# A change to a kernel

A Trainium2 kernel in raw Bass for eight cores. Each change is traced through the code before it is run; then its result is given, and at the end why.

## The inputs

The reference program's inputs, by name, type and shape, before any split over the cores:

~~~text
L0_attn_x: float32 [8, 2048, 1024]
L0_attn_W_in: float32 [1024, 3072]
L0_attn_b_in: float32 [3072]
L0_attn_k0: float32 [1, 1024, 128]
L0_attn_k1: float32 [1, 1024, 128]
L0_attn_gamma: float32 [1024]
L0_attn_beta: float32 [1024]
L0_attn_W_out: float32 [1024, 1024]
L0_attn_b_out: float32 [1024]
L0_ffn_enc_W: float32 [1024, 2048]
L0_ffn_enc_b: float32 [2048]
L0_ffn_s2c_W: float32 [2048, 64]
L0_ffn_s2c_b: float32 [64]
L0_ffn_rW1: float32 [64, 64]
L0_ffn_rb1: float32 [64]
L0_ffn_rW2: float32 [64, 8]
L0_ffn_rb2: float32 [8]
L0_ffn_We1: float32 [8, 64, 1024]
L0_ffn_be1: float32 [8, 1024]
L0_ffn_We2: float32 [8, 1024, 64]
L0_ffn_be2: float32 [8, 64]
L0_ffn_c2s_W: float32 [64, 2048]
L0_ffn_c2s_b: float32 [2048]
L0_ffn_dec_W: float32 [2048, 1024]
L0_ffn_dec_b: float32 [1024]
L0_ffn_ln_g: float32 [1024]
L0_ffn_ln_b: float32 [1024]
~~~

## The kernel

This version passes the check below. Parts that the changes do not touch are left out, as marked.

~~~python
import math
import numpy as np
import concourse.bass as bass
import concourse.mybir as mybir
from concourse.bass_utils import run_bass_kernel_spmd
F32 = mybir.dt.float32
BF16 = mybir.dt.bfloat16
Alu = mybir.AluOpType
Act = mybir.ActivationFunctionType
AX = mybir.AxisListType.X
D = 1024
CH = 128
TQ = 512
NTQ = TQ // CH
class Ticks:
    def __init__(self, nc, known):
        self.nc, self.known = nc, known
        self.sems, self.count, self.value = {}, {}, {}
    def sem(self, name):
        if name not in self.sems:
            self.sems[name] = self.nc.alloc_semaphore(name)
        return self.sems[name]
    def _up(self, by, name, key):
        self.count[name] = self.count.get(name, 0) + by
        assert (name, key) not in self.value, (name, key)
        self.value[name, key] = self.count[name]
        return self.sem(name), by
    def up(self, name, *key):
        return self._up(1, name, key)
    def dma(self, name, *key):
        return self._up(16, name, key)
    def at(self, name, *key):
        if self.known is None:
            return self.sem(name), 1
        return self.sem(name), self.known[name, key]
    def all(self, name):
        return self.sem(name), 1 if self.known is None else self.known[name, "all"]
    def table(self):
        out = dict(self.value)
        for name, n in self.count.items():
            out[name, "all"] = n
        return out
def make_consts():
# ... lines 44 to 46 left out
    F = np.stack([np.cos(ang), np.sin(ang)])
    G = np.stack([np.cos(ang).T, np.sin(ang).T]) / 128.0
# ... lines 49 to 55 left out
SHAPES = [
# ... lines 57 to 70 left out
WEIGHTS = [n for n, _ in SHAPES]
BANK_OF = {1: 0, 6: 0, 7: 0, 4: 0, 2: 1, 5: 2, 3: 2}
OPENS = (1, 2, 5)
T_OF = {4: 3, 5: 0, 6: 1, 7: 2}
B_OF = {1: (0, 0), 2: (1, 0), 3: (1, 1)}
READ_BEFORE = {6: "a", 7: "b", 4: "c", 3: "C22"}
LATE = (2, 3, 0, 1)
NR = 7
K1 = 1024
EPS = 1e-5
def in_turn(n):
    out = [(0, 1)]
    for g in range(n):
        out += [(g, 2), (g, 6), (g, 5), (g, 7)]
        if g + 1 < n:
            out.append((g + 1, 1))
        out += [(g, 4), (g, 3)]
    return out
def side_by_side():
    return [(g, p) for p in (1, 2, 6, 5, 7, 4, 3) for g in range(2)]
def out_order():
    return [(g, p) for p in (1, 5, 2, 6, 7, 4, 3) for g in range(2)]
def enc_order():
    out = [(0, 1), (0, 2), (1, 1), (1, 2), (0, 6), (0, 5), (0, 7), (1, 6), (0, 4), (0, 3), (1, 5), (1, 7)]
    return out + [(2, 1), (1, 4), (1, 3)] + in_turn(4)[15:]
def plain_slots():
    return [(i, s, j, th) for i in range(3) for s in range(2) for j in range(2) for th in range(2)]
PROJ = ("v", "x1", "x2")
SPIKES, SPIKE_SLOT = [], []
# ... lines 100 to 103 left out
QUADS = {}
# ... lines 105 to 133 left out
def _build(T, known):
    NQ = T // TQ
    nc = bass.Bass("TRN2", target_bir_lowering=False)
    ticks = Ticks(nc, known)
    up, dma, at, every = ticks.up, ticks.dma, ticks.at, ticks.all
    dx = nc.dram_tensor("x", [T, D], F32, kind="ExternalInput").ap()
    dy = nc.dram_tensor("y", [T, D], F32, kind="ExternalOutput").ap()
    dw = {n: nc.dram_tensor(n, s, F32, kind="ExternalInput").ap() for n, s in SHAPES}
    dcF = nc.dram_tensor("cF", [2, 128, 128], F32, kind="ExternalInput").ap()
    dcG = nc.dram_tensor("cG", [2, 128, 128], F32, kind="ExternalInput").ap()
    dcI = nc.dram_tensor("cI", [128, 128], F32, kind="ExternalInput").ap()
    dcJ = nc.dram_tensor("cJ", [128, 128], F32, kind="ExternalInput").ap()
    tw = nc.dram_tensor("tw", [4 * len(QUADS), 128, K1], F32, kind="Internal").ap()
    zcar = nc.dram_tensor("zcar", [4, 128, 2, 512], F32, kind="Internal").ap()
    gdram = nc.dram_tensor("gdram", [2, 8, 512], F32, kind="Internal").ap()
    def sb(name, p, cols):
        return nc.alloc_sbuf_tensor(name, [p, cols], F32).ap()
# ... lines 151 to 165 left out
    s_half = sb("s_half", 128, 4)
# ... lines 167 to 173 left out
    s_gA = sb("s_gA", 128, 8)
    s_bA = sb("s_bA", 128, 8)
# ... lines 176 to 179 left out
    pb = [nc.alloc_psum_tensor("pb%d" % i, [128, 512], F32).ap() for i in range(8)]
    F_R, F_I, G_R, G_I, IDENT, JOIN = (s_cons[:, i * 128:(i + 1) * 128] for i in range(6))
    CHUNKS = chunk_order(NQ)
    SLOT = {key: n for n, key in enumerate(CHUNKS)}
    A_OF = {1: 0, 2: 1, 3: 6, 4: 3, 5: 4, 6: 5, 7: 2}
    A5_OF = {1: 0, 2: 1, 3: 1, 4: 3, 5: 4, 6: 0, 7: 2}
    OUT_OF = {1: 2, 2: 3, 3: 3, 4: 1, 5: 4, 6: 2, 7: 0}
    def operand(kind, pr):
        if kind in PROJ:
            return s_m[:, A_OF[pr] * 1024:][:, 0:1024]
        if kind == "enc":
            return s_r2[:, A_OF[pr] * 1024:][:, 0:1024]
        if kind == "out":
            return s_r2[:, OUT_OF[pr] * 1024:][:, 0:1024]
        return s_m[:, A5_OF[pr] * 2048:][:, 0:2048]
    def blk(buf, n, size=1024):
        return buf[:, n * size:(n + 1) * size]
    def v_of(h):
        return s_m[:, 7168:9216] if h == 0 else s_u[:, 2048:4096]
    def x1_of(h):
        return s_m[:, 9216:11264] if h == 0 else s_u[:, 0:2048]
    s_small = s_m[:, 10240:11264]
    def utile(t):
        return s_u[:, t * D:(t + 1) * D]
    def xs(n):
        return s_cv[:, n * 1024:(n + 1) * 1024]
    s_lng, s_lnb, s_decb = xs(2), xs(3), xs(4)
    def cvset(u, m):
        return s_cv[:, (u % 3) * 2048 + m * 512:][:, 0:512]
    def part(bank):
        return bank[:, :].rearrange("p (t c) -> p t c", c=256)
    def tmp(bset, n):
        return s_abc[:, bset * 1536 + n * 512:][:, 0:512]
    def dst(kind, g, th, s):
        if kind == "x2":
            return blk(s_r2, 2 * th + g)[:, s * 512:(s + 1) * 512].rearrange("p (t c) -> p t c", c=256)
        if kind in ("v", "x1"):
            buf = (v_of if kind == "v" else x1_of)(g).rearrange("p (t d) -> p t d", d=512)
            return buf[:, 2 * th:2 * th + 2, s * 256:(s + 1) * 256]
        buf = s_u.rearrange("p (t d) -> p t d", d=D)
        if kind == "out":
            th = 1 - th
        return buf[:, 2 * th:2 * th + 2, g * 512 + s * 256:][:, :, 0:256]
    def bias(kind, g, th, s):
        if kind == "x2":
            return s_b2[:, 4 * g + 2 * s:4 * g + 2 * s + 2].unsqueeze(2).broadcast_to([128, 2, 256])
        if kind in ("v", "x1"):
            col = (0 if kind == "v" else 512) + s * 256
            return s_bias[:, col:col + 256].unsqueeze(1).broadcast_to([128, 2, 256])
        if kind == "out":
            return dst(kind, g, th, s)
        return s_decb[:, g * 512 + s * 256:][:, 0:256].unsqueeze(1).broadcast_to([128, 2, 256])
    def weights(kind):
        if kind in PROJ:
            return dw["L0_attn_W_in"][:, PROJ.index(kind) * D:(PROJ.index(kind) + 1) * D], 1024
        if kind == "out":
            return dw["L0_attn_W_out"], 1024
        if kind == "enc":
            return dw["L0_ffn_enc_W"], 1024
        return dw["L0_ffn_dec_W"], 2048
    def quarter(kind, g, i, j, sub):
        w, k = weights(kind)
        r = i * (k // 2) + sub * 512
        c = g * 512 + j * 256
        return w[r:r + 512, c:c + 256].rearrange("(kc p) m -> p kc m", p=128)
    def as_chunk(ap):
        return ap.rearrange("p (kc m) -> p kc m", m=256)
    def stat(name, t):
        o = (("ln12", "ln3", "ln4", "ln5", "ln6").index(name) * 4 + t) * 24
        return lambda lo, hi: s_st[:, o + lo:o + hi]
    def ksp(cj, part_, h):
        return s_ksp[:, cj * 2048 + part_ * 1024 + h * 512:][:, 0:512]
# ... lines 252 to 255 left out
    MHALF, ZERO = s_half[:, 0:2], s_half[:, 2:3]
    def home(n):
        if n >= 6:
            return [utile(t) for t in range(NTQ)]
        return [blk(s_hb, i) for i in range(3)] + [s_g]
    def staging(m):
        return s_m[:, 4096 + m * 1024:][:, 0:1024] if m < 3 else blk(s_r2, 6)
    SUMMED = [("out", g, 0) for g in range(2)] + [("enc", g, 0) for g in range(4)]
    SUMMED += [("dec", g, j) for g in range(2) for j in range(2)]
    def blocks_in(eng, n):
        kind, g, sub = SUMMED[n]
        for m, (i, j) in enumerate(((0, 0), (0, 1), (1, 0), (1, 1))):
            eng.dma_start(as_chunk(home(n)[m]), quarter(kind, g, i, j, sub)).then_inc(*dma("tw_in", n, m))
    def sums_out(eng, n):
        b11, b12, b21, b22 = home(n)
        quad = QUADS[SUMMED[n]]
        eng.wait_ge(*at("qsum", n))
        for m, src in enumerate((b11, b22, b12, b21)):
            eng.dma_start(tw[4 * quad + m], src).then_inc(*dma("tw_out%d" % quad, m))
    def c2s_bank(f, n, e):
        return 3 * (n % 2) + e if f + 1 == NQ else 6 + e
    def after_slot(n):
        out = []
        for j in range(NTQ):
            for name, at_ in (("st5", 6 * j + 4), ("ap5", 6 * j + 5), ("st6", 6 * j + 7), ("ap6", 6 * j + 8),
                              ("out", 6 * j + 9)):
                if at_ == n:
                    out.append((name, LATE[j]))
            for name, at_ in (("st12", 6 * j + 1), ("ap12", 6 * j + 2), ("turn0", 6 * j + 3), ("turn1", 6 * j + 4)):
                if at_ == n:
                    out.append((name, j))
        return out
    def per_e(a):
        return a.unsqueeze(2).broadcast_to([128, 4, 8])
    def sync_program(sp):
        def load(key):
            n = SLOT[key]
            kind, s, g, pr, sub = key
            if n >= NR:
                old = CHUNKS[n - NR]
                if old[0] in ("we1", "we2"):
                    sp.wait_ge(*at(old[0], old[1], 8 * old[2] + 7))
                elif old[0] == "dec":
                    sp.wait_ge(*at("mm", *old[:4], old[4]))
                elif old[0] in PROJ and old[1] == 0:
                    sp.wait_ge(*at("mm", old[0], 0, old[2], old[3], 1))
                    sp.wait_ge(*at("tw", old[0], old[2]))
                else:
                    sp.wait_ge(*at("mm", *old[:4], 0))
            buf, sem = s_ring[n % NR], dma("ring%d" % (n % NR), *key)
            if kind == "we1":
                sp.dma_start(buf[:, :], dw["L0_ffn_We1"][2 * g:2 * g + 2].rearrange("e k h -> (e k) h")).then_inc(*sem)
            elif kind == "we2":
                sp.dma_start(buf.rearrange("p (e hc m) -> p e hc m", e=2, m=64),
                             dw["L0_ffn_We2"][2 * g:2 * g + 2].rearrange("e (hc p) m -> p e hc m", p=128)
                             ).then_inc(*sem)
            elif kind in PROJ and s == 0:
                sp.dma_start(as_chunk(buf), quarter(kind, g, pr[0], pr[1], 0)).then_inc(*sem)
            elif pr in B_OF:
                sp.dma_start(as_chunk(buf), quarter(kind, g, *B_OF[pr], sub)).then_inc(*sem)
            else:
                if s == (1 if kind in PROJ else 0):
                    sp.wait_ge(*every("tw_out%d" % QUADS[kind, g, sub]))
                sp.dma_start(buf[:, :], tw[4 * QUADS[kind, g, sub] + T_OF[pr]]).then_inc(*sem)
        def rows(q, t):
            return dx[q * TQ + t * 128:q * TQ + (t + 1) * 128, :]
        def carry_in(a, h, cj):
            sp.wait_ge(*at("spill%d%d" % (h, cj), a - 1))
            if cj == 0:
                if h == 0 and a >= 2:
                    sp.wait_ge(*at("ev", "dec", a - 2, 1, "C12"))
                if h == 1:
                    sp.wait_ge(*at("inv", a, 0, 5))
                    sp.wait_ge(*at("w", a, 0, 6))
                to = s_cv[:, 4096:6144].rearrange("p (m c) -> p m c", c=512)[:, 0:3:2, :]
            else:
                to = s_abc[:, 1536:2560].rearrange("p (m c) -> p m c", c=512)
            sp.dma_start(to, zcar[2 * h + cj]).then_inc(*dma("carry%d%d" % (h, cj), a))
        def bias_in(a, h):
            if a or h:
                sp.wait_ge(*(at("ev", "x1", a, 0, "C12" if a else "C22") if h else at("bout", a - 1, 3)))
            for i in range(2):
                col = i * D + h * 512
                sp.dma_start(s_bias[:, i * 512:(i + 1) * 512],
                             dw["L0_attn_b_in"][col:col + 512].unsqueeze(0).broadcast_to([128, 512])
                             ).then_inc(*dma("bias%d" % i, a, h))
        def gates_in(f, pair):
            if pair == 0:
                sp.wait_ge(*at("gdram", f))
            if pair >= 2:
                sp.wait_ge(*at("o_ev", f, pair - 2))
            elif f:
                sp.wait_ge(*at("o_ev", f - 1, pair + 2))
            else:
                sp.wait_ge(*every("tw_out%d" % QUADS["enc", 3, 0]))
            for e in range(2):
                row = gdram[f % 2, 2 * pair + e:2 * pair + e + 1, :].broadcast_to([64, 512])
                sp.dma_start(s_g[64 * e:64 * e + 64, (pair % 2) * 512:(pair % 2 + 1) * 512], row
                             ).then_inc(*dma("gates%d" % (pair % 2), f, pair, e))
        sp.dma_start(IDENT, dcI[:, :]).then_inc(*dma("ident"))
        for t in range(NTQ):
            sp.dma_start(utile(t), rows(0, t)).then_inc(*dma("x%d" % t, 0))
        for p in range(-1, NQ):
            f, a = p, p + 1
            if f >= 0:
                for i, (g, pr) in enumerate(enc_order()):
                    if a < NQ and i in (1, 3, 14, 20):
# ... lines 363 to 365 left out
                        else:
                            sp.wait_ge(*at("tp_xf", f, t, 7))
                        sp.dma_start(xs(t % 2), rows(a, t)).then_inc(*dma("x%d" % t, a))
                    if f == 0 and i in (6, 14, 21):
                        n = (6, 14, 21).index(i)
                        if n:
                            sp.wait_ge(*every("tw_out%d" % QUADS[SUMMED[5 + n]]))
                        else:
                            sp.wait_ge(*at("app", "ln4", 0, 3))
                            for t in range(NTQ):
                                sp.wait_ge(*at("x1out%d" % t, 0))
# ... lines 377 to 420 left out
            if f >= 0:
# ... lines 422 to 425 left out
                sp.dma_start(s_small[0:64, :], dw["L0_ffn_c2s_W"][:, 0:1024]
                             ).then_inc(*dma("c2sw", f, 0))
                sp.dma_start(s_small[64:128, :], dw["L0_ffn_c2s_W"][:, 1024:2048]
                             ).then_inc(*dma("c2sw", f, 1))
            if a < NQ:
                for i, (g, pr) in enumerate(out_order()):
                    if i == 3:
                        sp.wait_ge(*at("ev", "x1", a, 1, "C12" if a else "C22"))
                        sp.dma_start(s_bias[:, :], dw["L0_attn_b_out"].unsqueeze(0).broadcast_to([128, 1024])
                                     ).then_inc(*dma("bo", a))
                        sp.wait_ge(*at("fwd", a, 1, 3))
                        for t in range(2, 4):
# ... lines 438 to 476 left out
    def tensor_program(pe):
# ... lines 478 to 528 left out
        def turn_xn(a, t, half):
            src = utile(t) if a == 0 else xs(t % 2)
            bank = pb[6 + half] if a == 0 else pb[7]
            if half == 0:
                pe.wait_ge(*at("app", "xn", a, t))
            if a == 0 and t:
                pe.wait_ge(*at("xn_dv" if half else "xn_at", a, t - 1, 4 * half + 3))
            elif a and half:
                pe.wait_ge(*at("xn_at", a, t, 3))
            elif a and t:
                pe.wait_ge(*at("xn_at", a, t - 1, 7))
            for k in range(4):
                kc = 4 * half + k
                pe.transpose(bank[:, k * 128:(k + 1) * 128], src[:, kc * 128:(kc + 1) * 128], IDENT
                             ).then_inc(*up("tp_xn", a, t, kc))
        def turn_xf(a, t):
            for half in range(2):
                if half == 0:
                    pe.wait_ge(*at("app", "ln4", a, t))
                if t:
                    pe.wait_ge(*at("xf_at", a, t - 1, half))
                for k in range(4):
                    kc = 4 * half + k
                    pe.transpose(pb[6 + half][:, k * 128:(k + 1) * 128], xs(t)[:, kc * 128:(kc + 1) * 128], IDENT
                                 ).then_inc(*up("tp_xf", a, t, kc))
        def s2c(f, g, th, s):
            buf = blk(s_hb, SPIKES.index((g, th, s)) % 6, 512)
            pe.wait_ge(*at("sig", f, g, th, s))
            for c in range(2):
                n = g * 4 + 2 * s + c
                mm = pe.matmul(pb[6][64 * c:64 * c + 64, th * 256:(th + 1) * 256],
                               s_small[:, n * 64:(n + 1) * 64], buf[:, c * 256:(c + 1) * 256],
                               start=(g, th, s) == SPIKES[0], stop=(g, th, s) == SPIKES[-1],
                               tile_position=(0, 64 * c), skip_group_check=True)
            if (g, th, s) == SPIKES[-1]:
                mm.then_inc(*up("s2c", f))
            else:
                mm.then_inc(*up("s2c_part", f, g, th, s))
        def join(f):
            pe.wait_ge(*at("part", f))
            pe.matmul(pb[7][:, :], JOIN, s_tmp[:, :], start=True, stop=True).then_inc(*up("join", f))
        def hidden(f):
            pe.wait_ge(*at("cont", f))
            pe.matmul(pb[6][0:64, :], s_rw1[:, :], s_cont[0:64, :], start=True, stop=True).then_inc(*up("rw1", f))
        def logits(f):
            pe.wait_ge(*at("tanh", f))
            for t in range(NTQ):
                mm = pe.matmul(pb[7][:, t * 8:(t + 1) * 8], s_of[0:64, t * 128:(t + 1) * 128], s_rw2[:, :],
                               start=True, stop=True, skip_group_check=True)
            mm.then_inc(*up("rw2", f))
        def turn_gates(f):
            pe.wait_ge(*at("chosen", f))
            for t in range(NTQ):
                mm = pe.transpose(pb[6][0:8, t * 128:(t + 1) * 128], s_gt[:, t * 8:(t + 1) * 8], IDENT)
            mm.then_inc(*up("gates_tp", f))
        def forward(a, h, u):
# ... lines 585 to 598 left out
            pe.matmul(pb[4][:, :], F_R, src, start=True, stop=True)
            pe.matmul(pb[5][:, :], F_I, src, start=True, stop=True).then_inc(*up("fwd", a, h, u))
        def inverse(a, h, u):
            cj, i = u // 4, u % 4
# ... lines 603 to 609 left out
            if cj == 0:
                pe.matmul(pb[7][:, :], G_R, wr, start=True, stop=False)
                pe.matmul(pb[7][:, :], G_I, wi, start=False, stop=True).then_inc(*up("inv", a, h, u))
            else:
                for c in range(4):
# ... lines 615 to 619 left out
        def first_layer(f, n):
            pair, hc = n // 8, n % 8
            c = SLOT["we1", f, pair, 0, 0]
            if hc == 0:
                pe.wait_ge(*at("ring%d" % (c % NR), *CHUNKS[c]))
            if n >= 2:
                pe.wait_ge(*at("relu", f, n - 2))
            for e in range(2):
                mm = pe.matmul(pb[2 * (n % 2) + e][:, :], s_ring[c % NR][64 * e:64 * e + 64, hc * 128:(hc + 1) * 128],
                               s_cont[64 * e:64 * e + 64, :], start=True, stop=True, tile_position=(64 * e, 0))
            mm.then_inc(*up("we1", f, n))
        def second_layer(f, n):
            pair, hc = n // 8, n % 8
            c = SLOT["we2", f, pair, 0, 0]
            if hc == 0:
                pe.wait_ge(*at("ring%d" % (c % NR), *CHUNKS[c]))
                if pair:
                    pe.wait_ge(*at("o_ev", f, pair - 1))
            pe.wait_ge(*at("relu", f, n))
            for e in range(2):
# ... lines 640 to 643 left out
        def join_of(f):
            pe.wait_ge(*at("of", f, 3))
            pe.matmul(pb[6][:, :], JOIN, s_of[:, :], start=True, stop=True).then_inc(*up("join_of", f))
        def c2s(f, n):
            if n == 0:
# ... lines 649 to 660 left out
        def turn_taps(cj):
            if cj == 0:
                pe.wait_ge(*every("setup"))
            for c in range(8):
                mm = pe.transpose(pb[4 + 2 * cj + c // 4][:, (c % 4) * 128:(c % 4 + 1) * 128],
                                  s_cv[:, cj * 1024 + c * 128:cj * 1024 + (c + 1) * 128], IDENT)
                if c % 4 == 3:
                    mm.then_inc(*up("taps_tp", cj, c // 4))
        def spectra(cj, half):
            pe.wait_ge(*at("taps_ev", 1, 1))
            if cj or half:
                pe.wait_ge(*at("kev", cj - (half == 0), 1 - half, 1))
            rhs = s_cv[:, 2048 + cj * 1024 + half * 512:][:, 0:512]
            pe.matmul(pb[4][:, :], F_R, rhs, start=True, stop=True)
            pe.matmul(pb[5][:, :], F_I, rhs, start=True, stop=True).then_inc(*up("kfwd", cj, half))
        pe.wait_ge(*at("ident"))
        for t in range(2):
            turn_xn(0, t, 0)
            turn_xn(0, t, 1)
        for p in range(-1, NQ):
            f, a = p, p + 1
            if f >= 0:
                ready = 0
                for n, (g, pr) in enumerate(enc_order()):
# ... lines 685 to 692 left out
                            waits = (at("sig", f, g - 2, 1, 0), at("ev", *before, "C11"), at("ev", *before, "C12"))
                    elif g == 0 and pr in (6, 5, 7, 3):
                        waits = (at("xfS", f, {6: "S2", 5: "S1", 7: "S3", 3: "S4"}[pr]),)
                    product("enc", f, g, pr, g % 2, *waits)
                    if n == 0:
                        pe.wait_ge(*at("s2cw", f))
                        pe.wait_ge(*every("setup2"))
                    if f == 0 and n in (1, 2):
                        turn_xf(0, n + 1)
                    if n == 3:
                        pe.wait_ge(*at("xf_at", f, 3, 1))
                    if n >= 3:
                        while ready < len(SPIKES) and SPIKE_SLOT[ready] + 2 <= n:
                            s2c(f, *SPIKES[ready])
                            ready += 1
                    for what, t in after_slot(n):
                        if a < NQ and what in ("turn0", "turn1"):
                            turn_xn(a, t, int(what[4]))
                tail = SPIKES[ready:]
            for h in range(2):
                if a == 0:
                    for n, (i, s, j, th) in enumerate(plain_slots()):
                        if n < 4 and h == 0:
                            pe.wait_ge(*at("xn_dv" if j else "xn_at", 0, 2 * th + 1, 4 * j + 3))
                        if j == 0 and th == 0 and (h or n >= 8):
                            ib, sb_ = divmod((i * 2 + s - 2) % 6, 2)
                            pe.wait_ge(*at("ev", PROJ[ib], 0, h if n >= 8 else 0, ("C21", "C22")[sb_]))
                        plain(i, h, s, j, th)
# ... lines 721 to 848 left out
    def vector_program(dv):
        def evict(kind, s, g, step):
            bset = PROJ.index(kind) % 2 if kind in PROJ else g % 2
            sub = 1 if kind == "dec" else 0
            X, Y, Z = (part(pb[3 * bset + i]) for i in range(3))
# ... lines 854 to 868 left out
        def evict_enc(f, g, step):
            bset = g % 2
            kept = tmp(bset, {"C11": 0, "C12": 1, "C22": 2}[step])
            bank = pb[3 * bset + (1 if step == "C11" else 2)]
            dv.wait_ge(*at("aev", "enc", f, g, {"C11": "a", "C12": "b", "C22": "c"}[step]))
            dv.wait_ge(*at("mm", "enc", f, g, {"C11": 2, "C12": 3, "C22": 7}[step], 0))
            dv.tensor_tensor(kept, kept, bank[:, :], Alu.add).then_inc(*up("ev", "enc", f, g, step))
        def evict_plain(i, h, s, th):
            kind = PROJ[i]
            dv.wait_ge(*at("mm", kind, 0, h, (1, s), th))
            dv.tensor_tensor(dst(kind, h, th, s), part(pb[2 * s + th]), bias(kind, h, th, s), Alu.add
                             ).then_inc(*up("ev", kind, 0, h, ("C11", "C12", "C21", "C22")[2 * th + s]))
        def stats(name, s, t, src):
            st = stat(name, t)
            dv.bn_stats(st(0, 6), src[:, 0:512])
            dv.bn_stats(st(6, 12), src[:, 512:1024])
            dv.drain()
            dv.bn_aggr(st(12, 14), st(0, 12))
            dv.drain()
            if name == "ln12":
                dv.tensor_scalar(st(15, 16), st(13, 14), 1.0 + EPS, EPS * EPS, Alu.mult, Alu.add)
            dv.tensor_scalar(st(14, 15), st(13, 14), EPS, None, Alu.add)
            dv.tensor_scalar(st(20, 21), st(12, 13), -1.0, None, Alu.mult).then_inc(*up("st_" + name, s, t))
# ... lines 892 to 915 left out
        def taps_turned(cj, half):
            dv.wait_ge(*at("taps_tp", cj, half))
            dv.tensor_copy(s_cv[:, 2048 + cj * 1024 + half * 512:][:, 0:512], pb[4 + 2 * cj + half][:, :]
                           ).then_inc(*up("taps_ev", cj, half))
        def spectra(cj, half):
            dv.wait_ge(*at("kfwd", cj, half))
            for part_ in range(2):
                dv.tensor_copy(ksp(cj, part_, half), pb[4 + part_][:, :]).then_inc(*up("kev", cj, half, part_))
# ... lines 924 to 941 left out
        def gate(a, h, u):
            cj, i = u // 4, u % 4
            dv.wait_ge(*at("inv", a, h, u))
            dv.drain()
            if cj == 0:
                x1 = x1_of(h)[:, i * 512:(i + 1) * 512]
                dv.tensor_tensor(x1, pb[7][:, :], x1, Alu.mult).then_inc(*up("gate", a, h, u))
            else:
                x2 = blk(s_r2, 2 * (i // 2) + h).rearrange("p (c q) -> p c q", q=256)
                x2 = x2[:, :, (i % 2) * 128:(i % 2 + 1) * 128]
                dv.tensor_tensor(x2, pb[7].rearrange("p (c t) -> p c t", t=128), x2, Alu.mult
                                 ).then_inc(*up("gate", a, h, u))
        def weigh(f, pair):
            dv.wait_ge(*at("we2", f, 8 * pair + 7))
            dv.wait_ge(*at("gates%d" % (pair % 2), f, pair, 1))
            gates = s_g[:, (pair % 2) * 512:(pair % 2 + 1) * 512]
            to = s_of if pair == 0 else s_tmp
            dv.drain()
            dv.scalar_tensor_tensor(to[:, :], pb[6][:, :], s_be2[:, pair:pair + 1], gates, Alu.add, Alu.mult
                                    ).then_inc(*up("o_ev", f, pair))
            if pair:
                dv.drain()
                dv.tensor_tensor(s_of[:, :], s_of[:, :], s_tmp[:, :], Alu.add).then_inc(*up("of", f, pair))
        def route(f):
            dv.wait_ge(*at("rw2", f))
            dv.tensor_tensor(lg3, pb[7][:, 0:32].rearrange("p (t e) -> p t e", e=8),
                             s_rb2.unsqueeze(1).broadcast_to([128, 4, 8]), Alu.add)
            dv.drain()
            dv.tensor_reduce(M1, lg3, AX, Alu.max)
            dv.drain()
            dv.tensor_tensor(lg3, lg3, per_e(M1), Alu.subtract).then_inc(*up("shifted", f))
# ... lines 973 to 989 left out
        def sums(buf, size, name, key, which, blocks):
            for m in which:
                to, left, right, op = blocks[m]
                dv.drain()
                dv.tensor_tensor(blk(buf, to, size), blk(buf, left, size), blk(buf, right, size), op
                                 ).then_inc(*up(name, key, m))
        SEVEN = {"S1": (4, 2, 3, Alu.add), "S2": (5, 4, 0, Alu.subtract), "S3": (2, 0, 2, Alu.subtract),
                 "S4": (6, 1, 5, Alu.subtract)}
        FIVE = {"S1": (4, 0, 1, Alu.add), "S3": (0, 2, 0, Alu.subtract), "S2": (2, 4, 2, Alu.subtract),
                "S4": (3, 3, 2, Alu.subtract)}
        STEPS = {1: ("a",), 2: ("C11",), 6: ("b",), 5: (), 7: ("c", "C22"), 4: ("C21",), 3: ("C12",)}
        def residual(a, t):
            dv.wait_ge(*at("app", "ln3", a, t))
            dv.wait_ge(*at("xr%d" % t, a))
            dv.tensor_tensor(utile(t), utile(t), xs(t), Alu.add).then_inc(*up("res1", a, t))
            dv.drain()
            stats("ln4", a, t, utile(t))
# ... lines 1007 to 1019 left out
        def last_affine(t):
            f, st, u = NQ - 1, stat("ln5", t), utile(t)
            dv.wait_ge(*at("rs_ln5", f, t))
            dv.wait_ge(*at("lngb", f - 1, 1))
            dv.scalar_tensor_tensor(u, u, st(20, 21), s_lng, Alu.add, Alu.mult)
            dv.drain()
            dv.scalar_tensor_tensor(u, u, st(16, 17), s_lnb, Alu.mult, Alu.add)
            dv.drain()
            stats("ln6", f, t, u)
        def last_norm(t):
            f, st = NQ - 1, stat("ln6", t)
            dv.wait_ge(*at("rs_ln6", f, t))
            dv.tensor_scalar(utile(t), utile(t), st(20, 21), st(16, 17), Alu.add, Alu.mult
                             ).then_inc(*up("last", t))
        for t in range(NTQ):
            dv.wait_ge(*at("x%d" % t, 0))
            stats("ln12", 0, t, utile(t))
        dv.wait_ge(*at("gb", 1))
        for t in range(NTQ):
            to = blk(s_m, 2 * (t // 2) + 1)
            dv.wait_ge(*at("tp_xn", 0, t, 7))
            for kc in range(4, 8):
                dv.tensor_scalar(to[:, (kc - 4) * 256 + (t % 2) * 128:][:, 0:128],
                                 pb[7][:, (kc - 4) * 128:(kc - 3) * 128], s_gA[:, kc:kc + 1], s_bA[:, kc:kc + 1],
                                 Alu.mult, Alu.add).then_inc(*up("xn_dv", 0, t, kc))
        for p in range(-1, NQ):
            f, a = p, p + 1
            if f >= 0:
                for n, (g, pr) in enumerate(enc_order()):
                    for step in STEPS[pr]:
                        if step in ("C11", "C22", "C12"):
                            evict_enc(f, g, step)
                    for what, t in after_slot(n):
                        if f >= 1 and what == "st5":
                            dv.wait_ge(*at("sigd", f - 1, t))
                            stats("ln5", f - 1, t, utile(t))
                        if f >= 1 and what == "st6":
                            dv.wait_ge(*at("aff", f - 1, t))
                            stats("ln6", f - 1, t, utile(t))
                        if a < NQ and what == "st12":
                            dv.wait_ge(*at("x%d" % t, a))
                            stats("ln12", a, t, xs(t % 2))
                    if a < NQ and n == 24:
                        dv.wait_ge(*at("xn_at", a, 3, 7))
                        if f == 0:
# ... lines 1065 to 1069 left out
            for h in range(2):
                if a < NQ:
                    for i in range(2):
                        dv.wait_ge(*at("bias%d" % i, a, h))
                if a == 0:
                    if h == 1:
# ... lines 1076 to 1161 left out
                            stats("ln3", a, t, utile(t))
# ... lines 1163 to 1168 left out
                    stats("ln3", a, t, utile(t))
# ... lines 1170 to 1172 left out
            if f >= 0:
                dv.wait_ge(*at("decb", f if a < NQ else f - 1))
                for n, (g, pr) in enumerate(side_by_side()):
                    if n == 2:
                        for t in (0, 1):
                            if a < NQ:
                                dv.wait_ge(*at("x1out%d" % t, a))
                                dv.wait_ge(*at("app", "ln4", a, t))
                            else:
                                dv.wait_ge(*at("yout%d" % t, f - 1))
                    if n == 8:
                        for t in (2, 3):
                            if a < NQ:
                                dv.wait_ge(*at("x1out%d" % t, a))
                                dv.wait_ge(*at("app", "ln4", a, t))
                            else:
                                dv.wait_ge(*at("yout%d" % t, f - 1))
# ... lines 1190 to 1226 left out
    def scalar_program(ac):
        def normed(name, s, t, to, src, n=0):
            st = stat(name, t)
            ac.wait_ge(*at("rs_" + name, s, t))
            return ac.activation(to, src, Act.Identity, bias=st(18 + n, 19 + n), scale=st(16 + n, 17 + n))
        def xn_turned(a, t, half):
            for k in range(4):
                kc = 4 * half + k
                bank = pb[6 + half] if a == 0 else pb[7]
                to = blk(s_m, 2 * (t // 2) + half)[:, k * 256 + (t % 2) * 128:][:, 0:128]
                ac.wait_ge(*at("tp_xn", a, t, 4 * half + 3))
                ac.activation(to, bank[:, k * 128:(k + 1) * 128], Act.Identity, bias=s_bA[:, kc:kc + 1],
                              scale=s_gA[:, kc:kc + 1]).then_inc(*up("xn_at", a, t, kc))
        def xf_turned(a, t):
            for half in range(2):
                to = blk(s_r2, 2 * (t // 2) + half).rearrange("p (c q) -> p c q", q=256)
                to = to[:, :, (t % 2) * 128:(t % 2 + 1) * 128]
                ac.wait_ge(*at("tp_xf", a, t, 4 * half + 3))
                ac.copy(to, pb[6 + half].rearrange("p (c t) -> p c t", t=128)).then_inc(*up("xf_at", a, t, half))
        def kept_enc(f, g, step):
            n = {"a": 0, "b": 1, "c": 2}[step]
            ac.wait_ge(*at("mm", "enc", f, g, {"a": 1, "b": 6, "c": 7}[step], 0))
            ac.copy(tmp(g % 2, n), pb[3 * (g % 2)][:, :]).then_inc(*up("aev", "enc", f, g, step))
        def spikes(f, g, th, s):
            n = SPIKES.index((g, th, s))
            buf = blk(s_hb, n % 6, 512)
            if th == 1 and s == 0:
                ac.wait_ge(*at("mm", "enc", f, g, 4, 0))
                src = pb[3 * (g % 2)]
            else:
                ac.wait_ge(*at("ev", "enc", f, g, {(0, 0): "C11", (1, 1): "C22", (0, 1): "C12"}[th, s]))
                src = tmp(g % 2, {(0, 0): 0, (1, 1): 2, (0, 1): 1}[th, s])
            if n >= 6:
                ac.wait_ge(*at("s2c_part", f, *SPIKES[n - 6]))
            for c in range(2):
                m = 4 * g + 2 * s + c
                act = ac.activation(buf[:, c * 256:(c + 1) * 256], src[:, c * 256:(c + 1) * 256], Act.Sigmoid,
                                    bias=s_encb[:, m:m + 1])
            act.then_inc(*up("sig", f, g, th, s))
        def relu(f, n):
            pair, hc = n // 8, n % 8
            ac.wait_ge(*at("we1", f, n))
            if n >= 3:
                ac.wait_ge(*at("we2", f, n - 3))
            for e in range(2):
                m = (2 * pair + e) * 8 + hc
                act = ac.activation(blk(s_hb, (n % 3) * 2 + e, 512), pb[2 * (n % 2) + e][:, :], Act.Relu,
                                    bias=s_be1[:, m:m + 1])
            act.then_inc(*up("relu", f, n))
        def spikes_c2s(f, n):
            ac.wait_ge(*at("c2s_mm", f, n))
            to = s_m[:, 0:8192].rearrange("p (th kh q) -> p th kh q", th=2, kh=2)
            for e in range(2):
                ac.activation(to[:, :, e, n * 256:(n + 1) * 256], part(pb[c2s_bank(f, n, e)]), Act.Sigmoid,
                              bias=s_c2sb[:, 8 * e + n:8 * e + n + 1]).then_inc(*up("c2s", f, 2 * n + e))
        def rows(q, t):
            return dy[q * TQ + t * 128:q * TQ + (t + 1) * 128, :]
        def store_x1(a, t):
            ac.wait_ge(*at("res1", a, t))
            ac.dma_start(rows(a, t), utile(t)).then_inc(*dma("x1out%d" % t, a))
        def z_of(a, t):
            ac.wait_ge(*at("z%d" % t, a))
            normed("ln12", a, t, utile(t), utile(t)).then_inc(*up("app", "z", a, t))
        def sigmoid_dec(f, t):
            ac.wait_ge(*at("ev", "dec", f, 1, "C21" if t >= 2 else "C12"))
            ac.activation(utile(t), utile(t), Act.Sigmoid, bias=ZERO).then_inc(*up("sigd", f, t))
        def route(f):
            ac.wait_ge(*at("rw1", f))
            ac.activation(s_of[0:64, :], pb[6][0:64, :], Act.Tanh, bias=s_rb1[:, 0:1]).then_inc(*up("tanh", f))
            ac.wait_ge(*at("shifted", f))
            ac.activation(s_gt[:, 32:64], s_gt[:, 0:32], Act.Exp, bias=ZERO).then_inc(*up("exp", f))
        def content(f):
            ac.wait_ge(*at("s2c", f))
            ac.copy(s_tmp[:, :], pb[6][:, :]).then_inc(*up("part", f))
            ac.wait_ge(*at("join", f))
            ac.activation(s_cont[:, :], pb[7][:, :], Act.Identity, bias=s_s2cb[:, 0:1]).then_inc(*up("cont", f))
        def proj_sums_out(i, h):
            quad = QUADS[PROJ[i], h, 0]
            ac.wait_ge(*at("tw", PROJ[i], h))
            for m in range(4):
                ac.dma_start(tw[4 * quad + m], staging(m)).then_inc(*dma("tw_out%d" % quad, m))
        def blocks_when_free(n):
            ac.wait_ge(*every("tw_out%d" % QUADS[SUMMED[n - 1]]))
            blocks_in(ac, n)
        def gates_out(f):
            ac.wait_ge(*at("gates_ev", f))
            ac.dma_start(gdram[f % 2], s_tmp[0:8, :]).then_inc(*dma("gdram", f))
        def load(dst_, src, sem):
            ac.dma_start(dst_, src).then_inc(*dma(sem, dst_.tensor.name, dst_.offset))
        ac.wait_ge(*at("memset"))
        for t in range(NTQ):
            normed("ln12", 0, t, utile(t), utile(t), 1).then_inc(*up("app", "xn", 0, t))
            if t == 0:
                ac.wait_ge(*at("gb", 1))
            xn_turned(0, t, 0)
        load(s_cons[:, 0:256].rearrange("p (s b) -> p s b", b=128), dcF.rearrange("s p b -> p s b"), "setup")
        for cj, k in enumerate(("L0_attn_k0", "L0_attn_k1")):
            load(s_cv[:, cj * 1024:(cj + 1) * 1024].rearrange("p (c t) -> p c t", t=128),
                 dw[k][0].rearrange("(c p) t -> p c t", p=128), "setup")
        load(s_cons[:, 256:512].rearrange("p (s b) -> p s b", b=128), dcG.rearrange("s p b -> p s b"), "setup")
        load(s_cons[:, 640:768], dcJ[:, :], "setup")
        for p in range(-1, NQ):
            f, a = p, p + 1
            if f >= 0:
                for n, (g, pr) in enumerate(enc_order()):
                    if f == 0 and n == 0:
                        ac.wait_ge(*every("setup2"))
                        ac.wait_ge(*every("tw_out%d" % QUADS[SUMMED[5]]))
                    if pr == 1:
                        kept_enc(f, g, "a")
                    if pr == 2:
                        spikes(f, g, 0, 0)
                    if pr == 6:
                        kept_enc(f, g, "b")
                    if pr == 7:
                        kept_enc(f, g, "c")
                        spikes(f, g, 1, 1)
                    if pr == 4:
                        spikes(f, g, 1, 0)
                    if pr == 3:
                        spikes(f, g, 0, 1)
                    for what, t in after_slot(n):
                        if f >= 1 and what == "st5":
                            sigmoid_dec(f - 1, t)
                        if f >= 1 and what == "ap5":
                            normed("ln5", f - 1, t, utile(t), utile(t)).then_inc(*up("app", "ln5", f - 1, t))
                        if f >= 1 and what == "ap6":
                            normed("ln6", f - 1, t, utile(t), utile(t)).then_inc(*up("app", "ln6", f - 1, t))
                        if a < NQ and what == "ap12":
                            normed("ln12", a, t, xs(t % 2), xs(t % 2), 1).then_inc(*up("app", "xn", a, t))
                        if a < NQ and what in ("turn0", "turn1"):
                            xn_turned(a, t, int(what[4]))
            for h in range(2):
                if a == 0 and h == 0:
# ... lines 1361 to 1392 left out
                sums_out(ac, 5)
            if f >= 0:
                ac.wait_ge(*at("join_of", f))
                ac.copy(s_tmp[:, :], pb[6][:, :]).then_inc(*up("of2", f))
                for n in range(8):
                    spikes_c2s(f, n)
            if a < NQ:
                for t in ((0, 1) if a == 0 else range(NTQ)):
                    normed("ln3", a, t, utile(t), utile(t)).then_inc(*up("app", "ln3", a, t))
                for t in (0, 1):
                    store_x1(a, t)
                    normed("ln4", a, t, xs(t), utile(t)).then_inc(*up("app", "ln4", a, t))
                if a == 0:
                    for t in (2, 3):
                        normed("ln3", a, t, utile(t), utile(t)).then_inc(*up("app", "ln3", a, t))
                    for t in (0, 1):
                        xf_turned(a, t)
                for t in (2, 3):
                    store_x1(a, t)
                    normed("ln4", a, t, xs(t), utile(t)).then_inc(*up("app", "ln4", a, t))
                for t in ((2, 3) if a == 0 else range(NTQ)):
                    xf_turned(a, t)
        f = NQ - 1
        def sigmoid_part(t, q, lo, hi, *done):
            ac.wait_ge(*at("ev", "dec", f, *done))
            u = utile(t)[:, lo:hi]
            ac.activation(u, u, Act.Sigmoid, bias=ZERO).then_inc(*up("sigq", f, t, q))
        for t in (2, 3):
            sigmoid_dec(f, t)
# ... lines 1422 to 1427 left out
    def gpsimd_program(gp):
# ... lines 1429 to 1441 left out
        def power(name, s, t):
            st = stat(name, t)
            k = 2 if name == "ln12" else 1
            gp.wait_ge(*at("st_" + name, s, t))
            gp.tensor_tensor(st(16, 16 + k), st(14, 14 + k), MHALF[:, 0:k], Alu.pow)
            gp.drain()
            gp.tensor_tensor(st(18, 18 + k), st(16, 16 + k), st(20, 21).broadcast_to([128, k]), Alu.mult
                             ).then_inc(*up("rs_" + name, s, t))
        def combine(a, h, u):
# ... lines 1451 to 1469 left out
            if i == 3 and a + 1 < NQ:
                z = blk(s_cv, u % 3, 2048).rearrange("p (m c) -> p m c", c=512)[:, 0:3:2, :]
                gp.dma_start(zcar[2 * h + cj], z).then_inc(*dma("spill%d%d" % (h, cj), a))
        def add_bout(a, t):
            gp.wait_ge(*at("app", "z", a, t))
            gp.wait_ge(*at("bo", a))
            gp.tensor_tensor(utile(t), utile(t), s_bias[:, :], Alu.add).then_inc(*up("bout", a, t))
        def affine(f, t):
            fl = f if f + 1 < NQ else f - 1
            gp.wait_ge(*at("app", "ln5", f, t))
            gp.wait_ge(*at("lngb", fl, 1))
            gp.tensor_tensor(utile(t), utile(t), s_lng, Alu.mult)
            gp.drain()
            gp.tensor_tensor(utile(t), utile(t), s_lnb, Alu.add).then_inc(*up("aff", f, t))
        def last_power(name, t):
            st = stat(name, t)
            gp.wait_ge(*at("st_" + name, NQ - 1, t))
            gp.tensor_tensor(st(16, 17), st(14, 15), MHALF[:, 0:1], Alu.pow).then_inc(*up("rs_" + name, NQ - 1, t))
        def store_y(f, t):
            gp.wait_ge(*(at("app", "ln6", f, t) if f + 1 < NQ else at("last", t)))
            gp.wait_ge(*at("x1out%d" % t, f))
            gp.dma_start(dy[f * TQ + t * 128:f * TQ + (t + 1) * 128, :], utile(t), accum_op=Alu.add
                         ).then_inc(*dma("yout%d" % t, f))
        def sum_dec(f, m):
            to, left, right, op = {"S1": (4, 2, 3, Alu.add), "S3": (2, 0, 2, Alu.subtract),
                                   "S2": (0, 4, 0, Alu.subtract), "S4": (1, 1, 0, Alu.subtract)}[m]
            gp.drain()
            for half in range(2):
                to_, left_, right_ = (blk(s_m, x, 2048)[:, half * 1024:(half + 1) * 1024] for x in (to, left, right))
                sum_ = gp.tensor_tensor(to_, left_, right_, op)
            sum_.then_inc(*up("dS", f, m))
        def load(dst_, src):
            gp.dma_start(dst_, src, allow_slow_non_contiguous=True).then_inc(*dma("setup2", dst_.tensor.name, dst_.offset))
        gp.memset(MHALF, -0.5)
        gp.memset(ZERO, 0.0).then_inc(*up("memset"))
        gp.drain()
        for i, (to, name) in enumerate(((s_gA, "L0_attn_gamma"), (s_bA, "L0_attn_beta"))):
            gp.dma_start(to[:, :], dw[name].rearrange("(kc p) -> p kc", p=128), allow_slow_non_contiguous=True
                         ).then_inc(*dma("gb", i))
        for t in range(NTQ):
            power("ln12", 0, t)
        load(s_b2[:, :], dw["L0_attn_b_in"][2048:3072].rearrange("(c p) -> p c", p=128))
        load(s_encb[:, :], dw["L0_ffn_enc_b"].rearrange("(mc p) -> p mc", p=128))
        load(s_c2sb[:, :], dw["L0_ffn_c2s_b"].rearrange("(mc p) -> p mc", p=128))
        load(s_be1[:, :], dw["L0_ffn_be1"].rearrange("e (mc p) -> p e mc", p=128))
        load(s_rw1[:, :], dw["L0_ffn_rW1"][:, :])
        load(s_rw2[:, :], dw["L0_ffn_rW2"][:, :])
        load(s_rb1[:, :], dw["L0_ffn_rb1"].unsqueeze(1))
        load(s_rb2[:, :], dw["L0_ffn_rb2"].unsqueeze(0).broadcast_to([128, 8]))
        for e in range(2):
            load(s_be2[64 * e:64 * e + 64, :], dw["L0_ffn_be2"].rearrange("(pair e) m -> e m pair", e=2)[e])
# ... lines 1521 to 1526 left out
            if u in (0, 1, 5, 6):
                sum_part(2 + u // 5, 2 * (u % 5))
                sum_part(2 + u // 5, 2 * (u % 5) + 1)
        for u in range(8):
            combine(0, 1, u)
            if u in (3, 4):
                sum_part(4, 2 * (u - 3))
                sum_part(4, 2 * (u - 3) + 1)
        for p in range(-1, NQ):
            f, a = p, p + 1
            if f >= 0:
                for n in range(len(enc_order())):
                    for what, t in after_slot(n):
                        if f >= 1 and what == "st5":
                            power("ln5", f - 1, t)
                        if f >= 1 and what == "ap5":
                            affine(f - 1, t)
                        if f >= 1 and what == "st6":
                            power("ln6", f - 1, t)
                        if f >= 1 and what == "out":
                            store_y(f - 1, t)
                        if a < NQ and what == "st12":
                            power("ln12", a, t)
                    if f == 0 and n in (6, 14, 21):
                        for m in range(4):
# ... lines 1552 to 1602 left out
def build_nc(T):
    _, table = _build(T, None)
    return _build(T, table)[0]
_CACHE = {}
def kernel(**inputs):
    x = np.ascontiguousarray(np.asarray(inputs["L0_attn_x"], dtype=np.float32))
    B, T, D_ = x.shape
# ... lines 1610 to 1620 left out
~~~

## The check

Each version is built for the chip and then run in the instruction-level simulator with its race detector on. The run must end, and the outputs must be finite and agree with the reference within bounds. A version can fail by a data race, a semaphore race, a deadlock, NaN or inf, wrong values, a read of memory that it has not written, or a refusal by the build. The simulator fills memory that was never written with NaN and refuses most reads of bytes that still belong to an earlier tile.

## Change 1, to the kernel above

~~~diff
--- before.py
+++ after.py
@@ -274,15 +274,16 @@
             eng.dma_start(tw[4 * quad + m], src).then_inc(*dma("tw_out%d" % quad, m))
     def c2s_bank(f, n, e):
         return 3 * (n % 2) + e if f + 1 == NQ else 6 + e
-    def after_slot(n):
+    def after_slot(f, n):
         out = []
+        late = 2 if f == 0 else 0
         for j in range(NTQ):
             for name, at_ in (("st5", 6 * j + 4), ("ap5", 6 * j + 5), ("st6", 6 * j + 7), ("ap6", 6 * j + 8),
                               ("out", 6 * j + 9)):
                 if at_ == n:
                     out.append((name, LATE[j]))
             for name, at_ in (("st12", 6 * j + 1), ("ap12", 6 * j + 2), ("turn0", 6 * j + 3), ("turn1", 6 * j + 4)):
-                if at_ == n:
+                if at_ + late == n:
                     out.append((name, j))
         return out
     def per_e(a):
@@ -702,10 +703,10 @@
                     if n == 3:
                         pe.wait_ge(*at("xf_at", f, 3, 1))
                     if n >= 3:
-                        while ready < len(SPIKES) and SPIKE_SLOT[ready] + 2 <= n:
+                        while ready < len(SPIKES) and SPIKE_SLOT[ready] + (4 if f == 0 and n < 9 else 2) <= n:
                             s2c(f, *SPIKES[ready])
                             ready += 1
-                    for what, t in after_slot(n):
+                    for what, t in after_slot(f, n):
                         if a < NQ and what in ("turn0", "turn1"):
                             turn_xn(a, t, int(what[4]))
                 tail = SPIKES[ready:]
@@ -1049,7 +1050,7 @@
                     for step in STEPS[pr]:
                         if step in ("C11", "C22", "C12"):
                             evict_enc(f, g, step)
-                    for what, t in after_slot(n):
+                    for what, t in after_slot(f, n):
                         if f >= 1 and what == "st5":
                             dv.wait_ge(*at("sigd", f - 1, t))
                             stats("ln5", f - 1, t, utile(t))
@@ -1313,12 +1314,18 @@
             ac.dma_start(gdram[f % 2], s_tmp[0:8, :]).then_inc(*dma("gdram", f))
         def load(dst_, src, sem):
             ac.dma_start(dst_, src).then_inc(*dma(sem, dst_.tensor.name, dst_.offset))
+        for i, (to, name) in enumerate(((s_gA, "L0_attn_gamma"), (s_bA, "L0_attn_beta"))):
+            ac.dma_start(to[:, :], dw[name].rearrange("(kc p) -> p kc", p=128), allow_slow_non_contiguous=True
+                         ).then_inc(*dma("gb", i))
         ac.wait_ge(*at("memset"))
-        for t in range(NTQ):
-            normed("ln12", 0, t, utile(t), utile(t), 1).then_inc(*up("app", "xn", 0, t))
-            if t == 0:
+        ac.activation(s_half[:, 3:4], ZERO, Act.Identity, bias=ZERO)
+        for pair in range(2):
+            for t in (2 * pair, 2 * pair + 1):
+                normed("ln12", 0, t, utile(t), utile(t), 1).then_inc(*up("app", "xn", 0, t))
+            if pair == 0:
                 ac.wait_ge(*at("gb", 1))
-            xn_turned(0, t, 0)
+            for t in (2 * pair, 2 * pair + 1):
+                xn_turned(0, t, 0)
         load(s_cons[:, 0:256].rearrange("p (s b) -> p s b", b=128), dcF.rearrange("s p b -> p s b"), "setup")
         for cj, k in enumerate(("L0_attn_k0", "L0_attn_k1")):
             load(s_cv[:, cj * 1024:(cj + 1) * 1024].rearrange("p (c t) -> p c t", t=128),
@@ -1345,7 +1352,7 @@
                         spikes(f, g, 1, 0)
                     if pr == 3:
                         spikes(f, g, 0, 1)
-                    for what, t in after_slot(n):
+                    for what, t in after_slot(f, n):
                         if f >= 1 and what == "st5":
                             sigmoid_dec(f - 1, t)
                         if f >= 1 and what == "ap5":
@@ -1402,11 +1409,12 @@
                 for t in (0, 1):
                     store_x1(a, t)
                     normed("ln4", a, t, xs(t), utile(t)).then_inc(*up("app", "ln4", a, t))
+                    if a == 0 and t == 0:
+                        xf_turned(0, 0)
                 if a == 0:
-                    for t in (2, 3):
-                        normed("ln3", a, t, utile(t), utile(t)).then_inc(*up("app", "ln3", a, t))
-                    for t in (0, 1):
-                        xf_turned(a, t)
+                    normed("ln3", 0, 2, utile(2), utile(2)).then_inc(*up("app", "ln3", 0, 2))
+                    xf_turned(0, 1)
+                    normed("ln3", 0, 3, utile(3), utile(3)).then_inc(*up("app", "ln3", 0, 3))
                 for t in (2, 3):
                     store_x1(a, t)
                     normed("ln4", a, t, xs(t), utile(t)).then_inc(*up("app", "ln4", a, t))
@@ -1503,9 +1511,6 @@
         gp.memset(MHALF, -0.5)
         gp.memset(ZERO, 0.0).then_inc(*up("memset"))
         gp.drain()
-        for i, (to, name) in enumerate(((s_gA, "L0_attn_gamma"), (s_bA, "L0_attn_beta"))):
-            gp.dma_start(to[:, :], dw[name].rearrange("(kc p) -> p kc", p=128), allow_slow_non_contiguous=True
-                         ).then_inc(*dma("gb", i))
         for t in range(NTQ):
             power("ln12", 0, t)
         load(s_b2[:, :], dw["L0_attn_b_in"][2048:3072].rearrange("(c p) -> p c", p=128))
@@ -1536,7 +1541,7 @@
             f, a = p, p + 1
             if f >= 0:
                 for n in range(len(enc_order())):
-                    for what, t in after_slot(n):
+                    for what, t in after_slot(f, n):
                         if f >= 1 and what == "st5":
                             power("ln5", f - 1, t)
                         if f >= 1 and what == "ap5":
~~~

### Trace

1. Hunks in order.
- `after_slot(f, n)`: `late = 2` at f=0 moves `st12/ap12/turn0/turn1` from 6j+1..4 to 6j+3..6; the f≥1 entries keep their slots.
- `tensor_program`: spike threshold +4 instead of +2 for f=0, n<9; touches s2c on pb[6]. The caller is updated.
- DVE caller updated.
- ACT preamble: the two `gb` DMAs move here; a new activation writes `s_half[:, 3:4]`; `normed` and `xn_turned` go by pairs.
- ACT caller updated.
- ACT end of out phase: `xf_turned(0, 0)` after ln4 of t=0, and `xf_turned(0, 1)` between ln3 of t=2 and t=3.
- Pool: `gb` loads removed; caller updated.

2. Do the shifted slots all exist? `in_turn(4)` has 1+7+7+7+6 = 28 entries, and `enc_order` has 12+3+13 = 28. At f=0, j=3 gives 21, 22, 23, 24, all below 28. j=0 gives 3, 4, 5, 6 and j=2 gives 15, 16, 17, 18. The four engines that call `after_slot` all pass f, so none goes out of step.

3. DVE has `n == 24: dv.wait_ge(*at("xn_at", a, 3, 7))`, and the last turn is now also in slot 24. Is that a cycle? Slot 24 is (3,5), and `STEPS[5]` is empty, so DVE owes nothing in that slot. PE runs product (3,5), any ready s2c, then `turn_xn(1, 3, 1)`. ACT has no branch for pr 5 and goes to `xn_turned`. PE's and ACT's waits in slots up to 24 rest on DVE evictions in slots up to 23, which DVE has issued. The wait follows the turn with nothing to spare, but no cycle appears. Closed.

4. Sync loads xs at i = 1, 3, 14, 20. Lines 363 to 365 are partly left out; only the `tp_xf` branch is printed. If loads 2 and 3 wait for turns of tiles 0 and 1, those now end at PE slots 6 and 12, earlier than 14 and 20. DVE's own `x%d` wait guards `st12`: t=2 at slot 15, t=3 at slot 21. The loads sit before the matching chunk of the ring, so no backward dependency forms.

5. Pool at f=0 has sums at n = 6, 14, 21. `power("ln12", 1, 2)` moves from 13 to 15, so it now comes behind the sums of 14. Those need blocks that sync loads at i=14 after `tw_out` of the previous sum. Turn 2 is used at PE slots 17 and 18, and nothing printed for i=14 needs that. t=1 was behind the sums of 6 before (slot 7) and still is (9). t=3 runs in slot 21 before that slot's sums. Pool's order is safe on the printed lines.

6. pb[7] in the moved turns. `turn_xn(1,0,0)` has no wait for its bank. The last user is `turn_xf(0,3)`, at n=2, and PE waits `xf_at(0,3,1)` at n=3; the turn is now at n=5. Later halves wait `xn_at`. After the loop, `join` waits `part`, which ACT increments after its slot-24 reads of pb[7] in its own FIFO order (the Trainium skill makes ACT a strict FIFO). Closed.

7. s2c delay. By the printed branches, spikes fall in slots 1, 3, 6, 8, 9, 11, 13 and on (`SPIKE_SLOT` itself is left out). At f=0, spike 0 goes at n=5, spike 1 at n=7; spike 2 would need 10 under +4, but at n=9 the threshold is +2, so it goes at 9. Order is kept by the `ready` counter, so the start flag stays first. The six buffers: spike 6 in slot 13 waits `s2c_part` of spike 0, issued at n=5, before any PE wait on slot-13 work. `s2c_part` counts follow the same order. No deadlock and no buffer is overwritten early.

8. `gb` on ACT. Values are 16 and 32 on one semaphore. Both readers wait `at("gb", 1)` = 32, the full sum, so neither partial completion nor order between the DMAs matters; the Trainium skill warns of an intermediate value with two DMAs in flight, and 32 is not intermediate. DVE reads `s_gA` after that wait; ACT waits before its first `xn_turned`. The tiles have their own allocations and nothing writes them earlier. The DMA is plain fp32 without cast or accumulate, legal on ACT; 1024 four-byte runs are far below 65,535 per engine. Pool's removed block had no waits with it, and `gp.drain()` still stands before `power` reads MHALF.

9. New activation: out `s_half[:, 3:4]`, in and bias ZERO. `s_half` has four columns; MHALF takes 0:2, ZERO 2:3, so column 3 is inside and unread on the printed lines. ZERO is written by the Pool memset that ACT has just waited for. SBUF fp32 operands are legal. Lines 252 to 255 are left out. Closed.

10. Preamble pairs. ACT: normed 0, 1; gb; turned 0, 1; normed 2, 3; turned 2, 3. The `app` increments stay 1, 2, 3, 4 and `xn_at` stays ascending. PE's `turn_xn(0,0,*)` needs app 1; `turn_xn(0,1,0)` needs app 2 and `xn_at(0,0,3)`, both reached; `turn_xn(0,1,1)` needs `xn_dv(0,0,7)`, which DVE gives after all four stats and gb. Normed 1 or 3 coming first needs only DVE stats and Pool power, both issued ahead without ACT. pb[6] is rewritten only after `xn_at`. Where PE turns t=2 and 3 is left out; they need normed 2 and `xn_at(0,1,3)`, still available in order.

11. Moved `xf_turned(0, 0)`. Is there a lost order? It used to follow ln3 of t=3, hence all of out. It writes s_r2 blocks 0 and 1. `OUT_OF` reads block 0 for pr 7 and block 1 for pr 4; pr 3, the last, reads block 3. `dst("out")` flips th, so rows 0 and 1 are finished by C21, at pr 4 in both g. `tp_xf(0,0)` waits ln4 of t=0, which needs that full row, so products 7 and 4 have completed. The write cannot overtake a reader. pb[6] and pb[7] are outside the six evict banks.

12. Does ACT now block on PE in a cycle? `xf_turned(0,0)` needs `turn_xf(0,0)`, which waits only app ln4 0, already incremented. `turn_xf(0,1)` needs ln4 1, which ACT issues before `xf_turned(0,1)`, and `xf_at(0,0,*)`. PE's placement of these two is left out, but the first enc product reads block 0 and tiles 2 and 3 are turned after it, so they sit before it. PE's out products need DVE evictions, and ln3 of t=2 and 3 waits on those, not the reverse. The `app` sequence ln3 0, 1, ln4 0, 1, ln3 2, 3, ln4 2, 3 is unchanged, as is `xf_at`.

13. Weighing. No certain fault was found. The riskiest new access is the earlier write of s_r2 blocks 0 and 1, closed by `pe.wait_ge(*at("app", "ln4", a, t))`; the tightest order is slot 24, closed by the empty `STEPS[5]`. Residual doubt is a deadlock through left-out PE or sync lines. The forecast is a pass.

Verdict before the run: it passes the check (chance of passing: 86 in 100).

### Result

The version passed the check. It also gave the right result on a Trainium2 chip.

## Why change 1 passed

A near version deadlocked:

~~~text
DeadlockException: Deadlock detected!
simulate(): machine quiescent with 5 timeline(s) still parked — deadlock:
  Core 0: ACT waits for DVE, DVE waits for ACT.
  Core 0: ACT is stuck at I-9745 (EventSemaphore, just before kernel.py:1264): ev (Sem112) is 48 and must be >= 49. DVE I-7372 (TensorTensor, kernel.py:876) would add 1, but comes 11 instructions after I-7361, where DVE is stuck; 261 more instructions would add to it.
  Core 0: DVE is stuck at I-7361 (EventSemaphore, just after kernel.py:892): xn_at (Sem103) is 44 and must be >= 48. ACT I-9750 (Activation, kernel.py:1239) would add 1, but comes 5 instructions after I-9745, where ACT is stuck; 67 more instructions would add to it.
[cut]
~~~

From that version to this one:

~~~diff
--- before.py
+++ after.py
@@ -277,5 +277,5 @@
     def after_slot(f, n):
         out = []
-        late = 3 if f == 0 else 0
+        late = 2 if f == 0 else 0
         for j in range(NTQ):
             for name, at_ in (("st5", 6 * j + 4), ("ap5", 6 * j + 5), ("st6", 6 * j + 7), ("ap6", 6 * j + 8),
~~~

It could most easily have broken at DVE's `if a < NQ and n == 24: dv.wait_ge(*at("xn_at", a, 3, 7))`. With `late = 2`, the last turn falls in slot 6·3+4+2 = 24, which is (3, 5). `STEPS[5]` is empty, and ACT has no branch for pr 5, so ACT reaches `xn_turned` in that slot without waiting for a new DVE eviction. DVE's wait is met, and DVE goes on to slot 25.

The near version's `late = 3` puts that turn in slot 25, (3, 7). There ACT first runs `kept_enc(f, g, "c")` and `spikes(f, g, 1, 1)`, which waits for DVE's `C22`, and only then the turn. DVE evicts `C22` in slot 25, after its slot-24 wait.

The message shows both sides. `xn_at` is 44 of 48: 16 from the start, 24 from tiles 0 to 2 and 4 from the first half of tile 3. ACT is stuck on `ev` 48 of 49, which is likely that `C22`; the message names the semaphore and not the key.

The rule comes from the code and the message: the turn must come on ACT before any ACT wait for an eviction that DVE issues after its wait.

The trace in hindsight. Step 3 decided it: slot 24 is (3, 5), DVE owes nothing there, ACT has no branch for it, and the wait follows the turn "with nothing to spare". The near version confirms that margin: one slot later deadlocks. Steps 4, 7, 10, 11 and 12 rest partly on left-out lines: the sync loads of lines 363 to 365, `SPIKE_SLOT`, PE's turns of tiles 2 and 3, `evict`, and PE's first two `turn_xf` calls. Step 3 also leans on `product`, whose definition is left out, as are some of the lines that set its waits. The pass settles the remaining doubt of a deadlock there for the simulator; the chip run separately gave the right result.

To carry over. When work is moved to later slots of a schedule that several engines walk, find each fixed-slot wait for that work, and check that on the producing engine the work still comes before any wait for what the waiting engine issues after it.
